# A change to a kernel

A Trainium2 kernel in raw Bass. Each change is traced through the code before it is run; then its result is given, and at the end why.

## The inputs

The reference program's inputs, by name, type and shape:

~~~text
L0_attn_a_x: float32 [1, 1024, 512]
L0_attn_a_wq_a: float32 [128, 512]
L0_attn_a_q_a_ln_w: float32 [128]
L0_attn_a_wq_b: float32 [4096, 128]
L0_attn_a_wkv_a: float32 [96, 512]
L0_attn_a_kv_a_ln_w: float32 [32]
L0_attn_a_wkv_b: float32 [6144, 32]
L0_attn_a_wo: float32 [512, 4096]
L0_attn_b_W_in: float32 [2048, 512]
L0_attn_b_conv_w: float32 [1024, 4]
L0_attn_b_conv_b: float32 [1024]
L0_attn_b_W_x: float32 [64, 1024]
L0_attn_b_W_dt: float32 [1024, 32]
L0_attn_b_b_dt: float32 [1024]
L0_attn_b_A_log: float32 [1024, 16]
L0_attn_b_D: float32 [1024]
L0_attn_b_W_out: float32 [512, 1024]
L0_ffn_W_gate: float32 [1376, 512]
L0_ffn_W_up: float32 [1376, 512]
L0_ffn_W_down: float32 [512, 1376]
~~~

## The kernel

This version passes the check below. Parts that the changes do not touch are left out, as marked.

~~~python
import math
from contextlib import ExitStack
import numpy as np
import concourse.bass as bass
from concourse import mybir
F32 = mybir.dt.float32
F32R = mybir.dt.float32r
BF16 = mybir.dt.bfloat16
ALU = mybir.AluOpType
ACT = mybir.ActivationFunctionType
AX_X = mybir.AxisListType.X
P = 128
S, DM = 1024, 512
NT = S // P
# ... lines 15 to 24 left out
FF = 1376
FT = -(-FF // P)
DI, NS, KC, RK = 1024, 16, 4, 32
DJ = DI // P
CH = 512
NCH = S // CH
TPC = CH // P
# ... lines 32 to 47 left out
        self.sem, self.base = handle, base
    def __call__(self, value):
        return self.sem, self.base + value
def layer(nc, x, wq_a, q_ln, wq_b, wkv_a, kv_ln, wkv_b, wo, w_in, conv_w, conv_b, w_x, w_dt, b_dt,
# ... lines 52 to 55 left out
    def sem(name):
        return top.enter_context(nc.semaphore(name))
    with top:
        bank = [top.enter_context(nc.psum_tensor(f"bank{i}", [P, 512], F32)) for i in range(8)]
        X = sb_in(top, "X", [P, NT, DM])
        scan_space = ExitStack()
        dA, dBu, Hs, DT, DTU = ([sb_in(scan_space, f"{n}{i}", [P, CH]) for i in range(ring)]
                                for n, ring in (("dA", 3), ("dBu", 3), ("Hs", 4), ("DT", 2), ("DTU", 2)))
        ssT = sb_in(scan_space, "ssT", [2 * (RK + 2 * NS), S])
# ... lines 65 to 67 left out
        ident = sb_in(top, "ident", [P, P])
# ... lines 69 to 86 left out
        class Norm:
# ... lines 88 to 112 left out
            def tensor_transpose(self, pe, t):
# ... lines 114 to 117 left out
                for c in range(DC):
                    last = pe.transpose(bank[i % 2][:, c * P:(c + 1) * P], Xn[i % 2][:, c * P:(c + 1) * P], ident[:])
                last.then_inc(self.psum_full.sem, 1)
            def scalar_high(self, act, t):
                i, b, cols = self.tile(t)
                act.wait_ge(*self.psum_full(i + 1))
                act.copy(self.high[:, :, cols], b).then_inc(self.high_done.sem, 1)
# ... lines 125 to 187 left out
        with nc.Block() as block:
            @block.sync
            def _(sp):
                rows = x[0].rearrange("(t p) d -> p t d", p=P)
                for i in range(4):
                    sp.dma_start(X[:, 2 * i:2 * i + 2, :], rows[:, 2 * i:2 * i + 2, :]).then_inc(ld_x, 16)
# ... lines 194 to 204 left out
            def _(pool):
                pool.memset(neghalf[:], -0.5).then_inc(const_step, 1)
                pool.memset(ident[:], 0.0).then_inc(const_step, 1)
                pool.memset(ones[:], 1.0).then_inc(consts, 1)
                pool.wait_ge(const_step, 2)
                pool.affine_select(out=ident[:], in_=ident[:], compare_op=ALU.not_equal, fill=1.0, base=0,
                                   pattern=[[-1, P]], channel_multiplier=1).then_inc(consts, 1)
                pool.wait_ge(consts, 2)
                pool.tensor_copy(identb[:], ident[:]).then_inc(consts, 1)
                pool.tensor_copy(identr[:], ident[:]).then_inc(consts, 1)
# ... lines 215 to 230 left out
            def _(pe):
                pe.wait_ge(consts, 4)
                pe.wait_ge(ld_a, 32)
                for c in range(DC):
                    if c >= 2:
                        pe.wait_ge(wa_low, c - 1)
                    pe.transpose(bank[2 + c % 2][:, 0:QR], wa_nat[:, c * P:(c + 1) * P], ident[:])
                    pe.transpose(bank[2 + c % 2][:, QR:NQW], wkva_nat[:, c * P:(c + 1) * P],
                                 ident[0:KVR + ROPE, 0:KVR + ROPE]).then_inc(wa_psum, 1)
# ... lines 240 to 258 left out
                for g in range(NG):
                    if g >= 2:
                        pe.wait_ge(wq_low, g - 1)
                    for j in range(HG):
                        h = HG * g + j
                        pe.transpose(bank[2 + g % 2][:, j * ROPE:(j + 1) * ROPE], wqb_nat[NOPE:P, h, :], ident[NOPE:P, NOPE:P])
# ... lines 265 to 269 left out
                for i in range(2):
                    for k in range(4):
                        last = pe.transpose(bank[i][:, k * P:(k + 1) * P], QAn[:, 4 * i + k, :], ident[:])
# ... lines 273 to 275 left out
                for i in range(2):
                    for k in range(4):
                        last = pe.transpose(bank[4 + i][0:QK, k * P:(k + 1) * P], KTM[:, 4 * i + k, :], ident[:])
                    last.then_inc(kt_psum, 1)
            @block.scalar
            def _(act):
                for c in range(DC):
                    act.wait_ge(wa_psum, c + 1)
                    act.copy(WaT[0][:, c, :], bank[2 + c % 2][:, 0:NQW]).then_inc(wa_high, 1)
                for t in range(NT):
                    na.scalar_high(act, t)
                for g in range(NG):
# ... lines 288 to 290 left out
                    for a in range(2):
                        act.copy(dst[:, :, 32 * a:32 * a + 32], src[:, :, a:ROPE:2])
                    act.copy(dst[:, :, ROPE:QW],
                             bank[6 + g % 2][:, 0:HG * KVR].rearrange("p (j w) -> p j w", j=HG)).then_inc(wq_high, 1)
                for i in range(2):
                    act.wait_ge(qn_psum, i + 1)
                    act.copy(QnT[0][:, i * 512:(i + 1) * 512], bank[i][:]).then_inc(qn_high, 1)
                for i in range(2):
                    act.wait_ge(kt_psum, i + 1)
                    act.copy(KTh[:, i * 512:(i + 1) * 512], bank[4 + i][0:QK, :]).then_inc(kt_high, 1)
# ... lines 301 to 366 left out
        with nc.Block() as block:
            @block.sync
            def _(sp):
                sp.dma_start(wv_nat[:], wkv_b.rearrange("(h m) r -> m h r", m=NOPE + VD)[NOPE:NOPE + VD]).then_inc(ld_kv, 16)
                rows = wo.rearrange("(c p) k -> p c k", p=P)
                for q in range(4):
                    if q >= 2:
                        sp.wait_ge(wot_psum, HQ * (q - 1))
                    sp.dma_start(wo_nat[q % 2][:], rows[:, :, q * HQ * VD:(q + 1) * HQ * VD]).then_inc(ld_wo[q], 16)
            @block.tensor
            def _(pe):
                pe.wait_ge(ld_kv, 32)
                for g in range(NG):
                    pe.wait_ge(ld_wo[g // 2], 16)
                    for j in range(HG):
# ... lines 382 to 384 left out
                        for c in range(DC):
                            last = pe.transpose(bank[h % 4][:, c * P:(c + 1) * P],
                                                wo_nat[g // 2 % 2][:, c, (h % HQ) * VD:(h % HQ + 1) * VD], ident[:])
# ... lines 388 to 396 left out
            def _(act):
                for g in range(NG):
                    for h in (HG * g + 1, HG * g + 3):
# ... lines 400 to 403 left out
                        act.copy(woT[:, g % 2, h % HG, :], bank[h % 4][:]).then_inc(wot_done, 1)
                    act.wait_ge(wvo_psum, g + 1)
                    act.copy(WVO[0][:, g, :], bank[6 + g % 2][:]).then_inc(wvo_high, 1)
# ... lines 407 to 494 left out
        with nc.Block() as block:
            @block.tensor
            def _(pe):
# ... lines 498 to 513 left out
                def transpose(n, at):
                    pe.wait_ge(rope_done, at(n + 1, NT))
                    if n >= 1:
                        pe.wait_ge(ql_done, at(n, NT))
                    for j in range(HG):
                        last = pe.transpose(bank[TB][0:QW, j * P:(j + 1) * P], Qtm[n % 2][:, j, :], ident[:])
                    last.then_inc(t_psum, 1)
                def chunk(n, c, at):
# ... lines 522 to 526 left out
                    for i, j in enumerate(heads):
                        last = pe.matmul(b[:, i * m:(i + 1) * m], qh[0:QW, j * P:(j + 1) * P], KTh[0:QW, a:a + m],
                                         start=(i == 0), stop=not diag, skip_group_check=True)
                    if diag:
                        for i in range(len(heads)):
                            last = pe.matmul(b[:, (i + 1) * m - P:(i + 1) * m], identb[:], maskqk[:],
                                             start=False, stop=True, skip_group_check=True)
# ... lines 534 to 560 left out
                def values(x, at):
# ... lines 562 to 565 left out
                    for j in range(HG):
                        last = pe.matmul(bank[OD[n % 2]][32 * j:32 * j + 32, 0:P], KTM[:, k, ROPE:QW],
                                         PT[x % NPT][:, j * P:(j + 1) * P], start=(k == 0), stop=(k == tile_of(n)),
                                         skip_group_check=True)
                    last.then_inc(pv_done, 1)
                def denominator(n, at):
# ... lines 572 to 576 left out
                    for j in range(HG):
                        last = pe.matmul(bank[OD[n % 2]][32 * j:32 * j + 32, P:2 * P], ones[:], src[:, j * P:(j + 1) * P],
                                         start=False, stop=True, skip_group_check=True)
                    last.then_inc(den_psum, 1)
                def side(kind, n, c, at):
                    if kind == "project":
                        project(n, at)
                    elif kind == "transpose":
                        transpose(n, at)
                    elif kind == "chunk":
                        chunk(n, c, at)
                    elif kind == "maxrow":
# ... lines 589 to 605 left out
            def _(dve):
# ... lines 607 to 643 left out
                def side(kind, n, c, at):
                    if kind == "project":
                        rope(n, at)
                    elif kind == "transpose":
                        low_part(n, at)
                    elif kind == "chunk":
                        maxima(n, c, at)
                    elif kind == "denominator":
# ... lines 652 to 689 left out
            def _(act):
                def high_part(n, at):
                    act.wait_ge(t_psum, at(n + 1, NT))
                    act.copy(QT[n % 4][0][0:QW, :], bank[TB][0:QW, :]).then_inc(qh_done, 1)
                def copy_max_row(n, at):
                    act.wait_ge(mrow_psum, at(n + 1, NT))
                    act.copy(QT[n % 4][0][QW:QK, :], bank[TB][QW:QK, :]).then_inc(mrow_done, 1)
                def probabilities(x, at):
# ... lines 698 to 705 left out
                    act.activation(PT[x % NPT][:], bank[ST[x % 3]][:], ACT.Exp, scale=SOFTMAX_SCALE).then_inc(p_done, 1)
                def side(kind, n, at):
                    if kind == "transpose":
                        high_part(n, at)
                    elif kind == "maxrow":
# ... lines 711 to 722 left out
        class FeedForward:
            PIECES = ((0, 2), (2, 5), (5, 8), (8, FT))
            def __init__(self, mem, tag):
                self.SG = [sb_in(mem, f"SG{i}_{tag}", [P, CH]) for i in range(2)]
                self.H = [sb_in(mem, f"H{i}_{tag}", [P, CH]) for i in range(2)]
# ... lines 728 to 746 left out
            def run(self, norm):
                PIECES, SG, H, Wg, Wu, Wd, HT = self.PIECES, self.SG, self.H, self.Wg, self.Wu, self.Wd, self.HT
                rows = [min(P, FF - f * P) for f in range(FT)]
                piece = [next(p for p, (a, b) in enumerate(PIECES) if f < b) for f in range(FT)]
                w_psum, w_high, w_low = (again(n, 3 * FT) for n in ("w_psum", "w_high", "w_low"))
                gate_psum, up_psum, silu_done, h_done, h_high, h_low = (
                    again(n, NCH * FT) for n in ("gate_psum", "up_psum", "silu_done", "h_done", "h_high", "h_low"))
# ... lines 754 to 756 left out
                def weight(f, m, hl):
                    r, b = rows[f], bank[(3 * f + m) % 2]
# ... lines 759 to 761 left out
                with nc.Block() as block:
# ... lines 763 to 774 left out
                    def _(pe):
                        def transpose(f, m):
                            if f >= FT:
                                return
                            i, r, p = 3 * f + m, rows[f], piece[f]
                            b, nat, k = bank[i % 2], self.nat[p % 2], f - PIECES[p][0]
                            if k == 0 and m == 0:
                                pe.wait_ge(*self.ld[p](self.loads[p]))
                            if i >= 2:
                                pe.wait_ge(*w_low(i - 1))
                            for c in range(DC):
                                if m < 2:
                                    last = pe.transpose(b[:, c * P:c * P + r], nat[m][0:r, k, c * P:(c + 1) * P],
                                                        ident[0:r, 0:r])
                                else:
                                    last = pe.transpose(b[0:r, c * P:(c + 1) * P], nat[2][:, c, k * P:k * P + r], ident[:])
                            last.then_inc(w_psum.sem, 1)
                        def product(f, ch, W, m, out, full):
                            r = rows[f]
                            tk = slice(ch * CH, (ch + 1) * CH)
                            for c in range(DC):
                                last = three_products(pe, out[0:r, :], [w[:, c, 0:r] for w in W[f % 2]],
                                                      [x[:, c, tk] for x in XnT], c == 0, c == DC - 1)
                            last.then_inc(full.sem, 1)
                        def down(p, t):
# ... lines 800 to 803 left out
                            for f in range(a, b):
                                last = three_products(pe, bank[6 + i % 2][:], [h[0:rows[f], t * P:(t + 1) * P] for h in HT[f % 4]],
                                                      [w[0:rows[f], :] for w in Wd[f % 5]], f == a, f == b - 1)
# ... lines 807 to 809 left out
                        for f in range(FT):
                            for ch in range(NCH):
                                n = NCH * f + ch
                                if ch == 0:
# ... lines 814 to 817 left out
                                product(f, ch, Wg, 0, bank[2 + n % 2], gate_psum)
                                transpose(f + 1, 1 + ch)
                                if n >= 2:
                                    pe.wait_ge(*h_done(n - 1))
                                product(f, ch, Wu, 1, bank[4 + n % 2], up_psum)
                            p = down_after(f)
                            if p is not None:
                                pe.wait_ge(*w_low(3 * PIECES[p][1]))
                                pe.wait_ge(*h_low(NCH * PIECES[p][1]))
# ... lines 827 to 829 left out
                        for t in range(NT):
                            if t % TPC == 0:
                                pe.wait_ge(*h_low(NCH * (FT - 1) + t // TPC + 1))
# ... lines 833 to 839 left out
                    def _(act):
                        def high(f, m):
                            if f < FT:
                                act.wait_ge(*w_psum(3 * f + m + 1))
                                dst, src = weight(f, m, 0)
                                act.copy(dst, src).then_inc(w_high.sem, 1)
                        def silu(n):
                            r = rows[n // NCH]
# ... lines 848 to 851 left out
                        def hidden_high(n):
                            f, ch = divmod(n, NCH)
                            act.wait_ge(*h_done(n + 1))
                            act.copy(HT[f % 4][0][0:rows[f], ch * CH:(ch + 1) * CH], H[n % 2][0:rows[f], :]).then_inc(h_high.sem, 1)
# ... lines 856 to 871 left out
                    def _(pool):
                        for n in range(NCH * FT):
                            f, ch = divmod(n, NCH)
                            pool.wait_ge(*h_high(n + 1))
                            cols = slice(ch * CH, (ch + 1) * CH)
                            pool.tensor_tensor(HT[f % 4][1][0:rows[f], cols], H[n % 2][0:rows[f], :],
                                               HT[f % 4][0][0:rows[f], cols].bitcast(F32), ALU.subtract).then_inc(h_low.sem, 1)
# ... lines 879 to 882 left out
                    def _(dve):
# ... lines 884 to 888 left out
                        def hidden(n):
                            r = rows[n // NCH]
# ... lines 891 to 930 left out
        with nc.Block() as block:
# ... lines 932 to 936 left out
            def _(act):
                for t in range(NT + 3):
                    if t < NT:
                        if t >= 2:
                            act.wait_ge(attn_psum, t - 1)
                        act.copy(OTs[t % 2][0][:], ot[:, :, t * P:(t + 1) * P]).then_inc(ot_high, 1)
# ... lines 943 to 988 left out
                @block.tensor
                def _(pe):
                    ready = 0
                    for i, t in enumerate(tiles):
                        if i >= 2:
                            pe.wait_ge(*added(i - 1))
                        for k in range(n):
                            last = pe.matmul(bank[2 + i % 2][:], lhs(k, t), rhs(k), start=(k == 0), stop=(k == n - 1))
                        last.then_inc(psum_full.sem, 1)
                        if norm is not None:
                            until = min(ready + 2, done) if ready < done else done + i - 1
                            for u in range(ready, until):
                                norm.tensor_transpose(pe, u)
                            ready = max(ready, until)
                    if norm is not None:
                        for u in range(ready, NT):
                            norm.tensor_transpose(pe, u)
                @block.vector
                def _(dve):
                    if norm is not None:
                        for t in range(done):
                            norm.vector_step(dve, t)
                    for i, t in enumerate(tiles):
                        dve.wait_ge(*psum_full(i + 1))
                        dve.tensor_tensor(X[:, t, :], bank[2 + i % 2][:], X[:, t, :], ALU.add).then_inc(added.sem, 1)
                        if norm is not None:
                            dve.wait_ge(*added(i + 1))
                            norm.vector_step(dve, t)
                    if norm is not None:
                        for t in range(NT, NT + 3):
                            norm.vector_step(dve, t)
                @block.gpsimd
                def _(pool):
                    if norm is not None:
                        for t in range(NT):
                            norm.pool_rstd(pool, t)
                @block.scalar
                def _(act):
                    if norm is not None:
                        for t in range(NT):
                            norm.scalar_high(act, t)
        ssm = ExitStack()
        XS = sb_in(ssm, "XS", [P, DJ, S])
        WoutT = sb_in(ssm, "WoutT", [P, DJ, DM])
        G = sb_in(ssm, "G", [P, DJ, S])
        WxT = sb_in(ssm, "WxT", [P, DJ, RK + 2 * NS])
        WdtT = sb_in(ssm, "WdtT", [RK, DI])
        convw = sb_in(ssm, "convw", [P, DJ, KC])
        convb = sb_in(ssm, "convb", [P, DJ])
        bdt = sb_in(ssm, "bdt", [P, DJ])
        dsk = sb_in(ssm, "dsk", [P, DJ])
        Aneg = sb_in(ssm, "Aneg", [P, DJ, NS])
        state = sb_in(ssm, "state", [P, DJ, NS])
        inp = ExitStack()
        WinT = [[[sb_in(inp, f"WinT{w}{k}{i}", [P, DC, P], F32R) for i in "hl"] for k in range(2)] for w in "xg"]
        win_nat = [sb_in(inp, f"win_nat{i}", [P, 2, DM]) for i in range(3)]
        wout_nat = [sb_in(inp, f"wout_nat{i}", [P, DC, P]) for i in range(3)]
        XP = [sb_in(inp, f"XP{i}", [P, KC - 1 + S]) for i in range(2)]
        acc = [sb_in(inp, f"acc{i}", [P, S]) for i in range(2)]
        wx_nat = sb_in(inp, "wx_nat", [RK + 2 * NS, DI])
        wdt_nat = sb_in(inp, "wdt_nat", [P, DJ, RK])
        inp.close()
        ld_in = [sem(f"ld_in{i}") for i in range(DJ)]
        ld_s, ld_v = sem("ld_s"), sem("ld_v")
        in_psum, in_high, in_low, small_psum, small_done = (sem("in_psum"), sem("in_high"), sem("in_low"),
# ... lines 1054 to 1063 stand in the diff
                rows_in = w_in.rearrange("(w j p) d -> j p w d", p=P, w=2)
                cols_out = w_out.rearrange("(c p) (j q) -> j p c q", p=P, q=P)
# ... lines 1066 to 1072 stand in the diff
                        sp.dma_start(convw[:], conv_w.rearrange("(j p) k -> p j k", p=P)).then_inc(ld_v, 16)
                        sp.dma_start(Aneg[:], a_log.rearrange("(j p) n -> p j n", p=P)).then_inc(ld_v, 16)
# ... lines 1075 to 1081 stand in the diff
            def _(pe):
                def transpose(j, w):
                    if j >= DJ:
                        return
                    i = 2 * j + w
                    pe.wait_ge(ld_in[j], 32)
                    if i >= 2:
                        pe.wait_ge(in_low, i - 1)
                    for c in range(DC):
                        last = pe.transpose(bank[i % 2][:, c * P:(c + 1) * P], win_nat[j % 3][:, w, c * P:(c + 1) * P], ident[:])
# ... lines 1092 to 1100 stand in the diff
                            last = pe.transpose(b[:, j * W3:(j + 1) * W3], wx_nat[:, j * P:(j + 1) * P], ident[0:W3, 0:W3])
                    elif i < DJ:
                        for c in range(DC):
                            last = pe.transpose(b[:, c * P:(c + 1) * P], wout_nat[i % 3][:, c, :], ident[:])
                    else:
# ... lines 1106 to 1111 stand in the diff
                        pe.wait_ge((xp_done, g_done)[w], n - 1)
                    for c in range(DC):
                        last = three_products(pe, bank[2 + 2 * w + n % 2][:], [m[:, c, :] for m in WinT[w][j % 2]],
                                              [m[:, c, ch * CH:(ch + 1) * CH] for m in XnT], c == 0, c == DC - 1)
                    last.then_inc((xp_psum, g_psum)[w], 1)
                transpose(0, 0)
                transpose(0, 1)
                for j in range(DJ):
                    transpose(j + 1, 0)
                    pe.wait_ge(in_low, 2 * j + 2)
# ... lines 1122 to 1132 stand in the diff
                    if j < DJ:
                        i = 2 * j + w
                        act.wait_ge(in_psum, i + 1)
# ... lines 1136 to 1142 stand in the diff
                        act.copy(WxT[:].rearrange("p j w -> p (j w)"), b[:]).then_inc(small_done, 1)
                    else:
                        m = i - DJ - 1
                        act.copy(WdtT[:, m * 512:(m + 1) * 512], b[0:RK, :]).then_inc(small_done, 1)
                def conv_silu(j):
                    act.wait_ge(conv_done, j + 1)
                    act.activation(XS[:, j, :], acc[j % 2][:], ACT.Silu, bias=convb[:, j:j + 1]).then_inc(xs_done, 1)
                high(0, 0)
                high(0, 1)
                act.wait_ge(a_clamped, 1)
                act.activation(Aneg[:], Aneg[:], ACT.Exp).then_inc(a_step, 1)
                act.wait_ge(a_step, 1)
                act.mul(Aneg[:], Aneg[:], -1.0).then_inc(a_step, 1)
                for j in range(DJ):
                    high(j + 1, 0)
                    if j >= 2:
                        act.wait_ge(conv_done, j - 1)
                    for ch in range(NCH):
                        n = NCH * j + ch
                        act.wait_ge(xp_psum, n + 1)
# ... lines 1163 to 1176 stand in the diff
            def _(pool):
                for i in range(2):
                    pool.memset(XP[i][:, 0:KC - 1], 0.0).then_inc(zero_done, 1)
                pool.memset(state[:], 0.0).then_inc(zero_done, 1)
            @block.vector
            def _(dve):
                def low(j, w):
                    if j < DJ:
                        i = 2 * j + w
                        high, low_ = WinT[w][j % 2]
                        dve.wait_ge(in_high, i + 1)
                        dve.tensor_tensor(low_[:], bank[i % 2][:].rearrange("p (c n) -> p c n", c=DC), high[:].bitcast(F32),
                                          ALU.subtract).then_inc(in_low, 1)
                low(0, 0)
                low(0, 1)
                dve.wait_ge(ld_v, 80)
                dve.tensor_scalar(Aneg[:], Aneg[:], A_LOG_MAX, None, ALU.min).then_inc(a_clamped, 1)
                dve.wait_ge(zero_done, 2)
                for j in range(DJ):
                    low(j + 1, 0)
                    low(j + 1, 1)
                    dve.wait_ge(xp_done, NCH * (j + 1))
                    if j >= 2:
                        dve.wait_ge(xs_done, j - 1)
                    a = acc[j % 2][:]
                    dve.tensor_scalar(a, XP[j % 2][:, KC - 1:], convw[:, j, KC - 1:KC], None, ALU.mult).then_inc(conv_step, 1)
                    for k in range(KC - 1):
                        dve.wait_ge(conv_step, 3 * j + k + 1)
                        dve.scalar_tensor_tensor(a, XP[j % 2][:, k:k + S], convw[:, j, k:k + 1], a, ALU.mult,
                                                 ALU.add).then_inc(conv_done if k == KC - 2 else conv_step, 1)
        mem = ExitStack()
        BC = sb_in(mem, "BC", [P, 2 * NS, CH])
        ss = sb_in(mem, "ss", [2 * W3, CH], F32R)
        pick = sb_in(mem, "pick", [2 * W3, W3], F32R)
        diag = [WxT[:].rearrange("p j w -> p (j w)")[:, i * P:(i + 1) * P] for i in range(2)]
        m3 = sb_in(mem, "m3", [P, 3, NT])
        r3 = sb_in(mem, "r3", [P, 3, NT])
        v3 = sb_in(mem, "v3", [P, 3, NT])
        nh3 = sb_in(mem, "nh3", [P, 3, NT])
        mem.close()
        SS, SSq = (x_[:].rearrange("p (k w) -> p k w", k=NT) for x_ in dA[0:2])
# ... lines 1218 to 1224 stand in the diff
                                                                              "dtu_done"))
        diag_done, y_done = sem("diag_done"), sem("y_done")
# ... lines 1227 to 1235 stand in the diff
            return i // (DJ * NS) * NS + i % NS + 1
        with nc.Block() as block:
            @block.tensor
            def _(pe):
                def delta(jj):
                    if jj >= 2:
                        pe.wait_ge(z_read, 2 * (jj - 1))
                    j = jj % DJ
                    pe.matmul(bank[4 + jj % 2][:], WdtT[:, j * P:(j + 1) * P], ssT[0:RK, tokens(jj)], start=True,
                              stop=True).then_inc(z_psum, 1)
                def rows(r):
                    if r:
                        pe.wait_ge(b_done, r)
                        pe.wait_ge(c_done, r)
                    if r == NS:
                        pe.wait_ge(ss_low, 2)
                    for k in range(2):
# ... lines 1253 to 1269 stand in the diff
                    rows(r)
# ... lines 1271 to 1289 stand in the diff
                        if m == 0:
                            pe.wait_ge(y_done, DJ)
                        if j == 0 and t >= 2:
                            pe.wait_ge(out_added, t - 1)
                        last = pe.matmul(bank[6 + t % 2][:], XS[:, j, t * P:(t + 1) * P], WoutT[:, j, :], start=(j == 0),
                                         stop=(j == DJ - 1))
                        if j == DJ - 1:
# ... lines 1297 to 1313 stand in the diff
                    act.wait_ge(bc_psum, r + 1)
# ... lines 1315 to 1324 stand in the diff
                    jj, n = divmod(i, NS)
                    if 3 <= i < DJ * NS + 3:
                        act.wait_ge(scan_done, i - 2)
                        act.copy(state[:, (i - 3) // NS, (i - 3) % NS:(i - 3) % NS + 1], Hs[(i - 3) % 4][:, CH - 1:CH]).then_inc(st_copied, 1)
                    if i < NJ * NS:
                        if n == 0:
                            act.wait_ge(dt_done, jj + 1)
# ... lines 1332 to 1350 stand in the diff
                pool.tensor_tensor(pick[:], ident[:, 0:W3], ident[:, W3:], ALU.add).then_inc(pick_done, 1)
                pool.wait_ge(sx_ms, 3)
                for i, (a, b) in enumerate(GROUPS):
                    pool.tensor_scalar(v3[:, i, :], m3[:, i, :], 1.0 / (b - a), 1e-6, ALU.mult, ALU.add).then_inc(sx_eps, 1)
                pool.wait_ge(sx_eps, 3)
                pool.wait_ge(nh3_set, 1)
                pool.tensor_tensor(r3[:], v3[:], nh3[:], ALU.pow).then_inc(sx_r, 1)
                def skip(jj):
                    if jj >= 2:
                        pool.wait_ge(y_acc, NS * (jj - 1))
                    pool.tensor_tensor(diag[jj % 2], ident[:], dsk[:, jj % DJ:jj % DJ + 1].to_broadcast([P, P]),
                                       ALU.mult).then_inc(diag_done, 1)
                def delta_u(jj):
                    pool.wait_ge(dt_done, jj + 1)
                    if jj >= 2:
                        pool.wait_ge(db_done, NS * (jj - 1))
                    pool.tensor_tensor(DTU[jj % 2][:], DT[jj % 2][:], XS[:, jj % DJ, tokens(jj)], ALU.mult).then_inc(dtu_done, 1)
                pool.wait_ge(sx_psum, 1)
                skip(0)
                delta_u(0)
                for i in range(NJ * NS):
                    jj, n = divmod(i, NS)
                    if n == 0:
                        pool.wait_ge(dtu_done, jj + 1)
                    if jj % DJ == 0:
                        pool.wait_ge(b_done, rows_made(i))
                    if i >= 3:
                        pool.wait_ge(scan_done, i - 2)
                    pool.tensor_tensor(dBu[i % 3][:], DTU[jj % 2][:], BC[:, n, :], ALU.mult).then_inc(db_done, 1)
                    if jj + 1 < NJ:
                        if n == 8:
                            skip(jj + 1)
                        if n == 13:
                            delta_u(jj + 1)
# ... lines 1385 to 1391 stand in the diff
                for i, (a, b) in enumerate(GROUPS):
                    dve.tensor_reduce(m3[:, i, :], SSq[:, :, a:b], AX_X, ALU.add).then_inc(sx_ms, 1)
                dve.wait_ge(sx_r, 1)
                for i, (a, b) in enumerate(GROUPS):
                    for o in (0, W3):
                        dve.tensor_tensor(twice[:, :, o + a:o + b], SS[:, :, a:b],
                                          r3[:, i, :].unsqueeze(2).to_broadcast([P, NT, b - a]), ALU.mult).then_inc(sx_n, 1)
                def low(ch):
                    dve.wait_ge(ss_high, ch + 1)
                    dve.tensor_tensor(ss[W3:, :], ssT[W3:, ch * CH:(ch + 1) * CH], ss[W3:, :].bitcast(F32),
                                       ALU.subtract).then_inc(ss_low, 1)
                def delta(jj):
                    dve.wait_ge(l_done, jj + 1)
                    if jj >= 2:
                        dve.wait_ge(da_done, NS * (jj - 1))
                        dve.wait_ge(dtu_done, jj - 1)
                    dve.tensor_tensor(DT[jj % 2][:], R, E, ALU.add).then_inc(dt_done, 1)
                def weigh(i):
                    dve.wait_ge(scan_done, i + 1)
                    if i < DJ * NS:
                        dve.wait_ge(st_copied, i + 1)
                    if i // NS % DJ == 0:
                        dve.wait_ge(c_done, rows_made(i))
                    h = Hs[i % 4][:]
                    dve.tensor_tensor(h, h, BC[:, NS + i % NS, :], ALU.mult).then_inc(hc_done, 1)
                def gate(jj):
                    dve.wait_ge(y_acc, NS * (jj + 1))
                    dve.tensor_tensor(XS[:, jj % DJ, tokens(jj)], bank[jj % 2][:], G[:, jj % DJ, tokens(jj)],
                                      ALU.mult).then_inc(y_done, 1)
                low(0)
                delta(0)
                for r in range(FIRST):
                    dve.wait_ge(bc_psum, r + 1)
                    dve.tensor_copy(BC[:, NS + r, :], bank[3][:]).then_inc(c_done, 1)
                for i in range(NJ * NS):
                    jj, n = divmod(i, NS)
                    if n == 11 and jj + 1 < NJ:
                        delta(jj + 1)
                    dve.wait_ge(da_done, i + 1)
                    dve.wait_ge(db_done, i + 1)
                    if i >= 4:
                        dve.wait_ge(y_acc, i - 3)
                    first = jj < DJ
                    if i == DJ * NS:
                        dve.wait_ge(st_copied, DJ * NS)
                    dve.tensor_tensor_scan(Hs[i % 4][:], dA[i % 3][:], dBu[i % 3][:],
                                           0.0 if first else state[:, jj % DJ, n:n + 1], ALU.mult, ALU.add).then_inc(scan_done, 1)
                    if i >= 2:
                        weigh(i - 2)
                    if i == SWITCH - NS + 2:
                        low(1)
                    if n == 4 and jj:
                        gate(jj - 1)
                    m = i - OUT0 - 2 * DJ - 2
                    if m >= 0 and m % (2 * DJ) == 0 and m // (2 * DJ) < TPC:
                        t = m // (2 * DJ)
                        dve.wait_ge(out_psum, t + 1)
                        dve.tensor_tensor(X[:, t, :], bank[6 + t % 2][:], X[:, t, :], ALU.add).then_inc(out_added, 1)
                weigh(NJ * NS - 2)
                weigh(NJ * NS - 1)
                gate(NJ - 1)
        ssm.close()
        ffn2 = ExitStack()
        f2 = FeedForward(ffn2, "f2")
# ... lines 1456 to 1459 left out
        project_onto_x("ssm", lambda j, t: XS[:, j, t * P:(t + 1) * P], lambda j: WoutT[:, j, :], DJ,
                       range(TPC, NT), Norm(), load_first)
# ... lines 1462 to 1477 left out
~~~

## The check

Each version is built for the chip and then run in the instruction-level simulator with its race detector on. The run must end, and the outputs must be finite and agree with the reference within bounds. A version can fail by a data race, a semaphore race, a deadlock, NaN or inf, wrong values, a read of memory that it has not written, or a refusal by the build. The simulator fills memory that was never written with NaN and refuses most reads of bytes that still belong to an earlier tile. The race detector takes semaphore waits and drains, with what follows from them, as order. Queue order serves between TensorE's matmuls and transposes, except in the row-tile case below; on another engine it does not order a compute instruction's write after an earlier compute instruction's read, whatever the distance. It also counts as data races, when nothing orders them, two engines on one PSUM bank and 32-partition quadrant, reads included; two matmuls from different row tiles of one tiling mode into one bank and quadrant; and two Pool instructions in which different Q7 cores both read or both write the same 16 partitions, the cores being counted from each operand's start partition. A wait on an engine's compute instruction covers its earlier compute instructions. Most reads of SBUF or PSUM bytes last written under another tensor's name are refused, padding included.

## Change 1, to the kernel above

~~~diff
--- before.py
+++ after.py
@@ -1054,10 +1054,10 @@
                                                             sem("small_psum"), sem("small_done"))
         xp_psum, xp_done, conv_step, conv_done, xs_done = (sem("xp_psum"), sem("xp_done"), sem("conv_step"),
                                                            sem("conv_done"), sem("xs_done"))
-        g_psum, g_done = sem("g_psum"), sem("g_done")
+        g_psum, g_done, sx_psum = sem("g_psum"), sem("g_done"), sem("sx_psum")
         a_clamped, a_step, zero_done = sem("a_clamped"), sem("a_step"), sem("zero_done")
         W3 = RK + 2 * NS
-        SMALL = [0, 1, 2, 3, 4, 5, DJ, 6, DJ + 1, 7, DJ + 2]
+        SMALL = [DJ, 0, 1, 2, 3, 4, 5, 6, DJ + 1, 7, DJ + 2]
         with nc.Block() as block:
             @block.sync
             def _(sp):
@@ -1066,7 +1066,7 @@
                 for j in range(DJ):
                     if j >= 3:
                         sp.wait_ge(in_psum, 2 * (j - 2))
-                        sp.wait_ge(small_psum, j - 2)
+                        sp.wait_ge(small_psum, SMALL.index(j - 3) + 1)
                     sp.dma_start(win_nat[j % 3][:], rows_in[j]).then_inc(ld_in[j], 16)
                     sp.dma_start(wout_nat[j % 3][:], cols_out[j]).then_inc(ld_in[j], 16)
                     if j == 0:
@@ -1075,7 +1075,7 @@
                         with nc.allow_non_contiguous_dma(reason="one value to a partition"):
                             for dst, src in ((convb, conv_b), (bdt, b_dt), (dsk, d_skip)):
                                 sp.dma_start(dst[:], src.rearrange("(j p) -> p j", p=P)).then_inc(ld_v, 16)
-                    if j == 1:
+                    if j == 0:
                         sp.dma_start(wx_nat[:], w_x).then_inc(ld_s, 16)
                         sp.dma_start(wdt_nat[:], w_dt.rearrange("(j p) r -> p j r", p=P)).then_inc(ld_s, 16)
             @block.tensor
@@ -1092,9 +1092,9 @@
                     last.then_inc(in_psum, 1)
                 def small(i):
                     k = SMALL.index(i)
-                    if k >= 2:
-                        pe.wait_ge(small_done, k - 1)
-                    b = bank[6 + k % 2]
+                    if k:
+                        pe.wait_ge(small_done, k)
+                    b = bank[6]
                     if i == DJ:
                         pe.wait_ge(ld_s, 32)
                         for j in range(DJ):
@@ -1106,6 +1106,15 @@
                         for k in range(4):
                             last = pe.transpose(b[0:RK, k * P:(k + 1) * P], wdt_nat[:, 4 * (i - DJ - 1) + k, :], ident[:])
                     last.then_inc(small_psum, 1)
+                def mix(j):
+                    pe.wait_ge(xs_done, j + 1)
+                    if j == 0:
+                        pe.wait_ge(small_done, 1)
+                    for t in range(NT):
+                        last = pe.matmul(bank[7][:, t * W3:(t + 1) * W3], XS[:, j, t * P:(t + 1) * P], WxT[:, j, :],
+                                         start=(j == 0 and t == 0), stop=(j == DJ - 1), skip_group_check=True)
+                    if j == DJ - 1:
+                        last.then_inc(sx_psum, 1)
                 def product(j, ch, w):
                     n = NCH * j + ch
                     if n >= 2:
@@ -1122,11 +1131,17 @@
                     product(j, 0, 0)
                     transpose(j + 1, 1)
                     product(j, 1, 0)
+                    if j == 0:
+                        small(DJ)
+                    product(j, 0, 1)
                     small(j)
-                    product(j, 0, 1)
                     product(j, 1, 1)
-                    if j >= DJ - 3:
+                    if j >= DJ - 2:
                         small(j + 3)
+                    if j >= 2:
+                        mix(j - 2)
+                mix(DJ - 2)
+                mix(DJ - 1)
             @block.scalar
             def _(act):
                 def high(j, w):
@@ -1136,7 +1151,7 @@
                         act.copy(WinT[w][j % 2][0][:], bank[i % 2][:].rearrange("p (c n) -> p c n", c=DC)).then_inc(in_high, 1)
                 def small(i):
                     act.wait_ge(small_psum, SMALL.index(i) + 1)
-                    b = bank[6 + SMALL.index(i) % 2]
+                    b = bank[6]
                     if i < DJ:
                         act.copy(WoutT[:, i, :], b[:]).then_inc(small_done, 1)
                     elif i == DJ:
@@ -1163,14 +1178,16 @@
                         act.copy(XP[j % 2][:, KC - 1 + ch * CH:KC - 1 + (ch + 1) * CH], bank[2 + n % 2][:]).then_inc(xp_done, 1)
                         if ch == 0:
                             high(j + 1, 1)
-                    small(j)
                     if j:
                         conv_silu(j - 1)
+                    if j == 0:
+                        small(DJ)
+                    small(j)
                     for ch in range(NCH):
                         n = NCH * j + ch
                         act.wait_ge(g_psum, n + 1)
                         act.activation(G[:, j, ch * CH:(ch + 1) * CH], bank[4 + n % 2][:], ACT.Silu).then_inc(g_done, 1)
-                    if j >= DJ - 3:
+                    if j >= DJ - 2:
                         small(j + 3)
                 conv_silu(DJ - 1)
             @block.gpsimd
@@ -1218,7 +1235,7 @@
         twice = BC[:, 0:2, :].rearrange("p a n -> p (a n)").rearrange("p (t c) -> p t c", t=NT)
         E, R = (x_[:] for x_ in Xn)
         GROUPS = ((0, RK), (RK, RK + NS), (RK + NS, W3))
-        sx_psum, sx_step, sx_ms, sx_eps, sx_r, sx_n = (sem(n) for n in ("sx_psum", "sx_step", "sx_ms", "sx_eps", "sx_r", "sx_n"))
+        sx_step, sx_ms, sx_eps, sx_r, sx_n = (sem(n) for n in ("sx_step", "sx_ms", "sx_eps", "sx_r", "sx_n"))
         st_psum, st_done, ss_high, ss_low, nh3_set, pick_done = sem("st_psum"), sem("st_done"), sem("ss_high"), sem("ss_low"), sem("nh3_set"), sem("pick_done")
         bc_psum, b_done, c_done = sem("bc_psum"), sem("b_done"), sem("c_done")
         z_psum, z_read, e_step, l_done, dt_done, dtu_done = (sem(n) for n in ("z_psum", "z_read", "e_step", "l_done", "dt_done",
@@ -1227,9 +1244,11 @@
         da_done, db_done, scan_done, hc_done, y_acc, st_copied = (sem(n) for n in ("da_done", "db_done", "scan_done", "hc_done",
                                                                                    "y_acc", "st_copied"))
         out_psum, out_added = sem("out_psum"), sem("out_added")
-        NJ, FIRST, LAG = NCH * DJ, 8, 6
+        NJ, FIRST, LAG = NCH * DJ, 12, 6
         SWITCH = (DJ - 1) * NS
         OUT0 = DJ * NS + 8
+        SOFTPLUS = (4, 6, 8, 10)
+        made_at = {r: 2 * (r - FIRST) for r in range(FIRST, NS)} | {NS + r: SWITCH + (3 * r + 1) // 2 for r in range(NS)}
         def tokens(jj):
             return slice(jj // DJ * CH, (jj // DJ + 1) * CH)
         def rows_made(i):
@@ -1253,17 +1272,13 @@
                         c = RK + k * NS + r % NS
                         last = pe.matmul(bank[2 + k][:], pick[:, c:c + 1].to_broadcast([2 * W3, P]), ss[:], start=True, stop=True)
                     last.then_inc(bc_psum, 1)
-                for t in range(NT):
-                    for j in range(DJ):
-                        last = pe.matmul(bank[0][:, t * W3:(t + 1) * W3], XS[:, j, t * P:(t + 1) * P], WxT[:, j, :],
-                                         start=(j == 0), stop=(j == DJ - 1))
-                last.then_inc(sx_psum, 1)
                 pe.wait_ge(sx_n, 6)
                 for t in range(NT):
-                    last = pe.transpose(bank[6 + t // TPC][:, t % TPC * P:(t % TPC + 1) * P], twice[:, t], ident[:])
+                    last = pe.transpose(bank[t // TPC][:, t % TPC * P:(t % TPC + 1) * P], twice[:, t], ident[:])
                 last.then_inc(st_psum, 1)
                 pe.wait_ge(st_done, 2)
                 delta(0)
+                delta(1)
                 pe.wait_ge(ss_low, 1)
                 pe.wait_ge(pick_done, 1)
                 for r in range(FIRST):
@@ -1271,19 +1286,17 @@
                 for i in range(NJ * NS):
                     jj, n = divmod(i, NS)
                     y = bank[jj % 2]
-                    if i < NS - FIRST:
-                        rows(FIRST + i)
                     if n == 0:
                         pe.wait_ge(diag_done, jj + 1)
                         if jj >= 2:
                             pe.wait_ge(y_done, jj - 1)
                         pe.matmul(y[:], diag[jj % 2], XS[:, jj % DJ, tokens(jj)], start=True, stop=False)
-                    if n == 1 and jj + 1 < NJ:
-                        delta(jj + 1)
+                    if n == 12 and jj + 2 < NJ:
+                        delta(jj + 2)
                     pe.wait_ge(hc_done, i + 1)
                     pe.matmul(y[:], ident[:], Hs[i % 4][:], start=False, stop=(n == NS - 1)).then_inc(y_acc, 1)
-                    if SWITCH <= i < SWITCH + NS:
-                        rows(NS + i - SWITCH)
+                    for r in (r for r in made_at if made_at[r] == i):
+                        rows(r)
                     m, odd = divmod(i - OUT0, 2)
                     if 0 <= m < TPC * DJ and not odd:
                         t, j = divmod(m, DJ)
@@ -1297,17 +1310,21 @@
                             last.then_inc(out_psum, 1)
             @block.scalar
             def _(act):
-                def softplus(jj):
-                    act.wait_ge(z_psum, jj + 1)
-                    if jj:
-                        act.wait_ge(dt_done, jj)
+                def softplus(jj, part):
                     b, bias = bank[4 + jj % 2][:], bdt[:, jj % DJ:jj % DJ + 1]
-                    act.activation(E, b, ACT.Abs, bias=bias).then_inc(z_read, 1)
-                    act.activation(R, b, ACT.Relu, bias=bias).then_inc(z_read, 1)
-                    act.wait_ge(z_read, 2 * jj + 2)
-                    act.activation(E, E, ACT.Exp, scale=-1.0).then_inc(e_step, 1)
-                    act.wait_ge(e_step, jj + 1)
-                    act.activation(E, E, ACT.Ln, bias=1.0).then_inc(l_done, 1)
+                    if part == 0:
+                        act.wait_ge(z_psum, jj + 1)
+                        if jj:
+                            act.wait_ge(dt_done, jj)
+                        act.activation(E, b, ACT.Abs, bias=bias).then_inc(z_read, 1)
+                    elif part == 1:
+                        act.activation(R, b, ACT.Relu, bias=bias).then_inc(z_read, 1)
+                    elif part == 2:
+                        act.wait_ge(z_read, 2 * jj + 2)
+                        act.activation(E, E, ACT.Exp, scale=-1.0).then_inc(e_step, 1)
+                    else:
+                        act.wait_ge(e_step, jj + 1)
+                        act.activation(E, E, ACT.Ln, bias=1.0).then_inc(l_done, 1)
                 def high(ch):
                     act.copy(ss[:], ssT[:, ch * CH:(ch + 1) * CH]).then_inc(ss_high, 1)
                 def row(r, k):
@@ -1315,10 +1332,11 @@
                     act.copy(BC[:, k * NS + r % NS, :], bank[2 + k][:]).then_inc((b_done, c_done)[k], 1)
                 for ch in range(NCH):
                     act.wait_ge(st_psum, 1)
-                    act.copy(ssT[:, ch * CH:(ch + 1) * CH], bank[6 + ch][:]).then_inc(st_done, 1)
+                    act.copy(ssT[:, ch * CH:(ch + 1) * CH], bank[ch][:]).then_inc(st_done, 1)
                 act.wait_ge(st_done, 1)
                 high(0)
-                softplus(0)
+                for part in range(4):
+                    softplus(0, part)
                 for r in range(FIRST):
                     row(r, 0)
                 for i in range(NJ * NS + 4):
@@ -1332,19 +1350,14 @@
                         if i >= 3:
                             act.wait_ge(scan_done, i - 2)
                         act.activation(dA[i % 3][:], DT[jj % 2][:], ACT.Exp, scale=Aneg[:, jj % DJ, n:n + 1]).then_inc(da_done, 1)
-                    r = i - LAG + FIRST
-                    if FIRST <= r < NS:
-                        row(r, 0)
-                        row(r, 1)
-                    r = i - LAG - SWITCH + NS
-                    if NS <= r < 2 * NS:
-                        row(r, 0)
-                        row(r, 1)
+                    for k in range(2):
+                        for r in (r for r in made_at if made_at[r] == i - LAG - k):
+                            row(r, k)
                     if i == SWITCH - NS:
                         act.wait_ge(b_done, NS)
                         high(1)
-                    if n == 6 and jj + 1 < NJ:
-                        softplus(jj + 1)
+                    if n in SOFTPLUS and jj + 1 < NJ:
+                        softplus(jj + 1, SOFTPLUS.index(n))
             @block.gpsimd
             def _(pool):
                 pool.memset(nh3[:], -0.5).then_inc(nh3_set, 1)
@@ -1385,7 +1398,7 @@
             @block.vector
             def _(dve):
                 dve.wait_ge(sx_psum, 1)
-                dve.tensor_copy(SS.rearrange("p k w -> p (k w)"), bank[0][:]).then_inc(sx_step, 1)
+                dve.tensor_copy(SS.rearrange("p k w -> p (k w)"), bank[7][:]).then_inc(sx_step, 1)
                 dve.wait_ge(sx_step, 1)
                 dve.tensor_tensor(SSq, SS, SS, ALU.mult).then_inc(sx_step, 1)
                 dve.wait_ge(sx_step, 2)
~~~

### Trace

1. The hunks in order:
 - Semaphores: `sx_psum` is created earlier. `SMALL` becomes [8,0,1,2,3,4,5,6,9,7,10].
 - SP: the wait on `small_psum` is recomputed, and the `wx_nat`/`wdt_nat` loads move to j==0.
 - PE `small`: bank 6 only, waiting `small_done` k. New `mix(j)` accumulates into bank 7. The PE loop is reordered.
 - ACT `small`: bank 6, with its calls reordered around `conv_silu`.
 - Second block: the `sx_psum` name is dropped there; `FIRST` goes 8→12; `SOFTPLUS` and `made_at` are new.
 - PE second block: the old mix loop is removed, the ssT transposes go to banks 0/1, `delta(1)` comes early with `delta(jj+2)` at n==12, and rows follow `made_at`.
 - ACT second block: softplus is split into four parts, ssT copies come from banks 0/1, and row copies run by `made_at` with a lag of `LAG + k`.
 - DVE: SS is copied from bank 7.

2. `small` order. PE issues small(8), small(0) at j=0, then 1..5, then 6 and 9 at j=6, then 7 and 10 at j=7. This equals `SMALL`. ACT calls them in the same order. `pe.wait_ge(small_done, k)` makes bank 6 strictly alternate between PE and ACT. Does small(7) (k=9) stall? It needs ACT's small(9), which stands at the end of ACT iteration 6 and waits only for PE's small(9) in iteration 6. It closes.

3. SP reuse: at j=3, `SMALL.index(0) + 1` = 2, the count after small(0), which last read `wout_nat[0]`. At j=7 it is index(4)+1 = 6. `ld_s` is still waited at its total of 32. Both close.

4. `mix`: 8 slices of 64 columns are 512 fp32, one bank. Only j=0, t=0 has start. Does this lose sums? The Trainium skill's PSUM page says that start clears the written-bits of the whole bank over the quadrants, so t=1..7 of j=0 overwrite and every j≥1 adds. No other matmul starts a group in bank 7 in this block. Reads: `xs_done` j+1 covers XS[:, j], and `small_done` 1 covers WxT, because DJ is first in `SMALL`. It closes.

5. First-block cycles. PE iteration j ends with mix(j-2), needing conv_silu(j-2) of ACT iteration j-1. That needs DVE's conv of j-2, which needs `xp_done` 2(j-1) and low(j-1, ·), all fed by earlier PE iterations. conv_silu(j-1), now ahead of small(j) on ACT, waits for DVE iteration j-1, which needs nothing from small(j). mix(7) needs conv_silu(7), which runs after ACT's loop and does not depend on `mix`. No cycle.

6. Second-block start. DVE waits `sx_psum` 1 before reading bank 7, and Pool waits it before `skip(0)` overwrites WxT through `diag`. Transposes write banks 0/1; ACT copies them, and PE's `wait_ge(st_done, 2)` precedes the first y matmul on bank 0. delta(1) writes bank 5, new in this block. delta(jj+2) waits `z_read` 2(jj+1), which is both reads by softplus(jj) of the same bank. It closes.

7. softplus parts run at n=4,6,8,10 and DVE's delta at n==11. Part 0 waits `dt_done` jj before E is rewritten; R in part 1 follows on the same engine after that wait. Parts 2 and 3 keep `z_read` and `e_step`. Row copies aside, ACT at n=10 waits on another engine only for `scan_done` of index n=7, so DVE at 11 can be fed. It closes.

8. `made_at` values: r=12..15 → 0,2,4,6. For the second half, SWITCH=112 and `(3 * r + 1) // 2` gives 0,2,3,5,6,8,9,...: r=16→112, 17→114, 18→115, 19→117, 20→118, and so on. Is a BC row replaced too early? Row 16+r is made after `hc_done` of an index at or above 112+r, and weigh follows the scan that waited `db_done`, so both old reads are past. It closes as to overwriting. Gaps of 1 occur, first at 114→115.

9. The handshake on banks 2/3. PE: rows(r) has `pe.wait_ge(b_done, r)` and `pe.wait_ge(c_done, r)`, then increments `bc_psum`. ACT: row(r,k) has `act.wait_ge(bc_psum, r + 1)`, then copies and increments `b_done` or `c_done`. ACT's loop is
`for k in range(2):` / `for r in (r for r in made_at if made_at[r] == i - LAG - k):` / `row(r, k)`.
So B of r is copied at made_at+6 and C at made_at+7, with k=0 before k=1 inside an iteration.

10. With gaps of 2: r=12 (made at 0) has B at ACT i=6, C at i=7; r=13 (made at 2) has B at i=8. C of 12 precedes B of 13. Can ACT reach i=7 while PE stands at rows(13), index 2? ACT 7 needs `scan_done` 5, so scan 4, which needs `y_acc` 1; PE has issued y through 2. Fine. r=14 and 15 are alike. `high(1)` at i=96 waits `b_done` 16, satisfied from i=12. For r=16 (112): B at 118, C at 119; r=17 (114): B at 120. Fine.

11. With a gap of 1: at ACT i=121, k=0 selects made_at==115, so row(18,0) comes first; k=1 selects made_at==114, row(17,1), second. row(18,0) waits `bc_psum` 19, given only by PE's rows(18). rows(18) first waits `c_done` 18. `c_done` has 12 from DVE's `range(FIRST)` plus ACT's row(12,1) to row(16,1), 5 in all: 17. The eighteenth is row(17,1), queued behind row(18,0) on ACT. PE waits for ACT and ACT waits for PE. Does another producer of `c_done` exist? Among the printed increments there is only DVE's FIRST loop and `row(·,1)`. The cycle stands.

12. Does anything avoid it? The order is fixed in one instruction stream, so speeds do not matter. ACT does reach i=121: its dA there needs `scan_done` 119, so scan 118, which needs `y_acc` 115, and PE does the y matmul of 115 before rows(18). Both then stop for good. DVE starves for dA of 122, and Pool stops after it.

13. Weighing: the first block, bank 7 accumulation, softplus and BC reuse hold. The row handshake holds at gaps of two and fails at the first gap of one, at index 115 on PE and 121 on ACT, on every schedule. No earlier race or bad value was found before that point. The forecast is a deadlock.

Verdict before the run: it deadlocks (chance of passing: 3 in 100).

### Result

The version deadlocked.

~~~text
DeadlockException: Deadlock detected!
simulate(): machine quiescent with 33 timeline(s) still parked — deadlock:
  core 0 I-10467: parked on SemWait { wait: SyncWait { sync_type: semaphore, id: 236, ant_name: Some("scan_done"), wait_mode: sem_ge_imm, wait_value: Some(121), wait_reg: None }, receive_overhead_ns: 35 }
  core 0 I-11730: parked on SemWait { wait: SyncWait { sync_type: semaphore, id: 238, ant_name: Some("y_acc"), wait_mode: sem_ge_imm, wait_value: Some(117), wait_reg: None }, receive_overhead_ns: 7 }
  core 0 I-12643: parked on SemWait { wait: SyncWait { sync_type: semaphore, id: 97, ant_name: Some("barrier_Pool_Activation_PE_DVE_SP_release"), wait_mode: sem_ge_imm, wait_value: Some(1), wait_reg: None }, receive_overhead_ns: 0 }
  core 0 I-8720: parked on SemWait { wait: SyncWait { sync_type: semaphore, id: 225, ant_name: Some("c_done"), wait_mode: sem_ge_imm, wait_value: Some(18), wait_reg: None }, receive_overhead_ns: 29 }
[cut]
~~~

## Trying a fix

Step 11 found this fault. The message's `c_done` 18 is PE in rows(18); `y_acc` 117 is DVE before scan 120 and `scan_done` 121 is Pool at 123, both following. ACT's `bc_psum` 19 lies in the cut. C of 17 must precede B of 18.

~~~diff
--- before.py
+++ after.py
@@ -1351,5 +1351,5 @@
                             act.wait_ge(scan_done, i - 2)
                         act.activation(dA[i % 3][:], DT[jj % 2][:], ACT.Exp, scale=Aneg[:, jj % DJ, n:n + 1]).then_inc(da_done, 1)
-                    for k in range(2):
+                    for k in (1, 0):
                         for r in (r for r in made_at if made_at[r] == i - LAG - k):
                             row(r, k)
~~~

ACT at 121 now runs row(17,1), then row(18,0), so `c_done` reaches 18 and rows(18) can go on. At every gap of one, C of the earlier row needs the scan at its making index plus 4, hence only `y_acc` that PE has given. The last C comes at ACT 142, before weigh(143) needs it. Counts and lags stay the same. The remaining risk is a race or bad value after index 115 that the deadlock hid, or a left-out line; it looks small. Chance of passing: 91 in 100.

The patched version passed the check.

The pass confirms that, in the simulator, issuing C of the older row first lets the whole scan finish within the bounds; the patched version was not run on a chip. The patch cures the fault: at 121 `row(17, 1)` no longer stands behind a copy that needs it. It adds no wait and keeps `made_at`, `FIRST` at 12 and both lags. It gives up only B's place ahead of C within an iteration.

## Why change 1 failed

The deciding rule comes from the code: one ACT stream issues its copies in order, and PE will not make row r until both copies of the rows before it are done. Before the change ACT ran `row(r, 0)` and `row(r, 1)` together in one iteration, so no newer row could come between them.

A chip would hang as well (not run): the waits are unsatisfiable in program order, a kind of cause the Trainium skill's page on debugging hangs names.

The trace in hindsight. The forecast was right and by the real cause. Step 11 decided it.

Step 12 is false in "DVE starves for dA of 122": DVE stops earlier, at index 120, because PE stopped after y of 115 with `y_acc` at 116; dA of 121 is issued before ACT blocks.

The patched version's pass bears out, in the simulator only, what the trace closed on the `SMALL` order, bank 7 accumulation, the split softplus and BC row reuse. The trace named no second fault, and none showed. No step that decided the case rested on left-out lines.

To carry over. When a change sets how often a handshaken row is produced and splits its two copies over consecutive consumer steps, and the producer waits for both copies of a row before it makes the next, list the consumer's issue order at the smallest gap and check that each older row's second copy precedes the newer row's first.
